# A change to a kernel

A Trainium2 kernel in raw Bass. Each change is traced through the code before it is run; then its result is given, and at the end why.

## The inputs

From the reference program:

~~~python
kernel_name = 'mk_prb_d1_jaxref_r4_f2f730'
~~~

The reference program's inputs, by name, type and shape:

~~~text
L0_attn_x: float32 [16, 512, 256]
L0_attn_Wq: float32 [256, 256]
L0_attn_Wk: float32 [256, 256]
L0_attn_Wv: float32 [256, 256]
L0_attn_Wo: float32 [256, 256]
L0_ffn_router_w: float32 [32, 256]
L0_ffn_router_bias: float32 [32]
L0_ffn_gate_w: float32 [32, 128, 256]
L0_ffn_up_w: float32 [32, 128, 256]
L0_ffn_down_w: float32 [32, 256, 128]
L0_ffn_sgate_w: float32 [512, 256]
L0_ffn_sup_w: float32 [512, 256]
L0_ffn_sdown_w: float32 [256, 512]
~~~

## The kernel

This version passes the check below. Parts that the changes do not touch are left out, as marked.

~~~python
from contextlib import ExitStack
import numpy as np
import concourse.bass as bass
from concourse import mybir
F32 = mybir.dt.float32
BF16 = mybir.dt.bfloat16
I32 = mybir.dt.int32
U32 = mybir.dt.uint32
ALU = mybir.AluOpType
ACT = mybir.ActivationFunctionType
AX = mybir.AxisListType
P = 128
BATCH, SEQ, D = 16, 512, 256
NT = SEQ // P
KC = D // P
NH, DH = 16, 16
NG, GH = 4, 4
E, TOPK, HE, HS = 32, 4, 128, 512
NM = HS // P
TOKENS = BATCH * SEQ
NPART = 3
Q_PART = [0, 0, 0, 1, 1, 2]
K_PART = [0, 1, 2, 0, 1, 0]
NSTACK = len(Q_PART)
KROWS = NSTACK * DH
MROWS = KROWS + NPART
# ... lines 27 to 35 left out
MAX_UNITS = [(0, 0, 4, 4), (1, 0, 4, 2), (2, 0, 2, 1), (2, 2, 2, 1), (3, 0, 2, 1), (3, 2, 2, 1)]
NU1 = len(MAX_UNITS)
NU2 = GH + 1
# ... lines 39 to 108 stand in the diff
    table = nc.dram_tensor("table", (TABLE, 2), I32, kind="Internal").ap()
    y_dram = nc.dram_tensor("y_dram", (TOKENS * TOPK, D), F32, kind="Internal").ap()
    ctx = ExitStack()
    with ctx:
        def sb(name, shape, dt=F32, where=None):
            return (where or ctx).enter_context(nc.sbuf_tensor(name, shape, dt))
        def sem(name):
            return ctx.enter_context(nc.semaphore(name))
# ... lines 117 to 119 left out
        counts = sb("counts", [P, E])
        ps_g = [ctx.enter_context(nc.psum_tensor(f"ps_g{i}", [P, 512], F32)) for i in range(3)]
        ps_u = [ctx.enter_context(nc.psum_tensor(f"ps_u{i}", [P, 2, 512], F32)) for i in range(2)]
# ... lines 123 to 127 left out
def phase_a(nc, sb_, sem, ident, identb, iota_e, counts, ps_g, ps_u, ps_av, x, wqkvr, wo, wgu_s, wd_s, bias,
            rope_cos, rope_sin, values, sum_dram, table):
    stack = ExitStack()
    with stack:
# ... lines 132 to 136 left out
        w_d = sb("w_d", [P, NM, D])
# ... lines 138 to 142 left out
        before = sb("before", [P, P], BF16)
# ... lines 144 to 151 left out
        xn = sb("xn", [P, NT, D])
        xn_t = sb("xn_t", [P, KC, SEQ])
# ... lines 154 to 158 left out
        q_t = sb("q_t", [P, NPART, KC, SEQ], BF16)
        k_t = sb("k_t", [P, NPART, KC, SEQ], BF16)
        v_new = sb("v_new", [P, NT, D])
        logits = sb("logits", [P, NT, E])
        q_st = sb("q_st", [P, NH, SEQ], BF16)
# ... lines 164 to 168 left out
        neg_t = sb("neg_t", [NPART * GH, 2, SEQ], BF16)
        probs = [sb(f"probs{i}", [P, NU2, 1024]) for i in range(2)]
        av = sb("av", [P, SEQ])
        rden = sb("rden", [P, NT, GH])
        attn = sb("attn", [P, NT, D])
        attn_t = sb("attn_t", [P, KC, SEQ])
        th = sb("th", [P, 2, SEQ])
        gth = sb("gth", [P, SEQ])
        hid = sb("hid", [P, NM, SEQ])
# ... lines 178 to 192 left out
        slotf = sb("slotf", [P, NT * TOPK])
        slot = sb("slot", [P, NT * TOPK], I32)
        dest_f = sb("dest_f", [P, NT * TOPK])
        entry = sb("entry", [P, NT * TOPK, 2], I32)
# ... lines 197 to 203 stand in the diff
        scattered = sem("scattered")
        xn_ready, parts_ready, v_placed = sem("xn_ready"), sem("parts_ready"), sem("v_placed")
        v_ready = sem("v_ready")
        passed_pool, passed_dve, passed_sp = sem("passed_pool"), sem("passed_dve"), sem("passed_sp")
        neg_parts, tanh_done, av_out, exps, chosen_ready = \
            sem("neg_parts"), sem("tanh_done"), sem("av_out"), sem("exps"), sem("chosen_ready")
        pe = {n: sem("pe_" + n) for n in ("xT", "qk", "vr", "qT", "kT", "gate", "up", "s1", "negT", "s2", "av", "avT",
                                          "aT", "sum", "rank")}
        dve_front, dve_chain, pool_chain, ex_ready, rope1 = \
            sem("dve_front"), sem("dve_chain"), sem("pool_chain"), sem("ex_ready"), sem("rope1")
        STACK_DMAS = NSTACK * 2
        SCATTERS = 2 * 16 * NT * TOPK
        def done(name, b, k):
            return b * TIMES[name] + k + 1
# ... lines 218 to 234 stand in the diff
            def link(self, b, ins, apart=False):
                ins.then_inc(self.s, 1)
                self.k = self.k % self.per + 1
                self.eng.wait_ge(self.s, b * self.per + self.k)
                if apart:
                    hold(self.eng, self.passed)
            def closed(self):
                assert self.k == self.per, (self.k, self.per)
        @block.sync
        def _(sp):
            sp.dma_start(w_qkvr[:, :, :], wqkvr.rearrange("(c p) n -> p c n", p=P)).then_inc(weights, 16)
            sp.dma_start(cos[:, :, :], rope_cos.rearrange("(t p) c -> p t c", p=P)).then_inc(weights, 16)
            sp.dma_start(sin[:, :, :], rope_sin.rearrange("(t p) c -> p t c", p=P)).then_inc(weights, 16)
            sp.dma_start(bias_bc[:, :], bias.partition_broadcast(P)).then_inc(weights, 16)
            sp.dma_start(w_gu[:, :, :], wgu_s.rearrange("(c p) n -> p c n", p=P)).then_inc(weights, 16)
            sp.dma_start(w_d[:, :, :], wd_s.rearrange("(c p) n -> p c n", p=P)).then_inc(weights, 16)
            sp.dma_start(w_o[:, :, :], wo.rearrange("(c p) n -> p c n", p=P)).then_inc(weights, 16)
            def tokens(dram, b):
                return dram[bass.ds(b * SEQ, SEQ), :].rearrange("(t p) d -> p t d", p=P)
            def stack_rows(nb, step, env):
                sp.wait_ge(S["q_t"], done("q_t", nb, NT - 1))
                sp.wait_ge(S["k_t"], done("k_t", nb, NT - 1))
                for c in range(KC):
                    if not env[3]:
                        sp.wait_ge(pe["s2"], nb * NG * NU2 - (KC - 1 - c) * 2 * NU2)
                    for dst, src, which in ((q_st, q_t, Q_PART), (k_st, k_t, K_PART)):
                        for s in range(NSTACK):
                            sp.dma_start(dst[DH * s:DH * (s + 1), 8 * c:8 * c + 8, :],
                                         src[:, which[s], c, :]
                                         ).then_inc(stacked[c], 16)
# ... lines 265 to 271 stand in the diff
                    if env[0].get((("xT", 0), 0)):
                        x_load(b + 1)
# ... lines 274 to 282 stand in the diff
                    sp.dma_start(tokens(sum_dram, b), osum[:, :, :]).then_inc(sum_out, 16)
            sp.dma_start(xin[:, :, :], tokens(x, 0)).then_inc(x_in, 16)
            sp.wait_ge(inited, 1)
# ... lines 286 to 292 stand in the diff
            blank = probs[0][:, :, :].rearrange("p u n -> p (u n)")[:, 0:2 * TABLE // P].bitcast(I32)
            chain = Chain(pool, pool_chain, 4 * NT, passed_pool)
            made = [0]
# ... lines 296 to 327 left out
            def qkv(nb, step, env):
                t = step[1]
                pool.wait_ge(S["rope"], done("rope", nb, t))
                chain.link(nb, pool.tensor_tensor(rqk[:], rp1[:, t % 2, :], rp2[:, t % 2, :], ALU.add))
                if not (env[3] and t < 2):
                    pool.wait_ge(pe["kT"], NT * nb + t - 1)
                hold(pool, passed_pool)
                chain.link(nb, pool.tensor_copy(parts[:, t % 2, 0, :], rqk[:]))
                pool.wait_ge(parts_ready, NT * nb + t)
                chain.link(nb, pool.tensor_tensor(rres[:], rqk[:], parts[:, t % 2, 0, :], ALU.subtract), apart=True)
                chain.link(nb, pool.tensor_copy(parts[:, t % 2, 1, :], rres[:]))
                pool.tensor_tensor(parts[:, t % 2, 2, :], rres[:], parts[:, t % 2, 1, :],
                                   ALU.subtract).then_inc(parts_ready, 1)
# ... lines 341 to 363 stand in the diff
            def xT(nb, step, env):
                t, bank = step[1], env[0][step, 0][0]
                act.wait_ge(pe["xT"], NT * nb + t + 1)
                if t == 0 and not env[3]:
                    act.wait_ge(pe["up"], NM * nb)
                nc.scalar.activation(xn_t[:, :, t * P:(t + 1) * P],
# ... lines 370 to 376 stand in the diff
                    if not env[3]:
                        act.wait_ge(chosen_ready, nb)
                nc.scalar.activation(v_new[:, t, :], ps_g[bank][:, 0:D], ACT.Copy).then_inc(v_ready, 1)
                nc.scalar.activation(logits[:, t, :], ps_g[bank][:, D:D + E], ACT.Copy).then_inc(S["logits"], 1)
            def partsT(nb, step, env):
                t = step[1]
                for k, (dst, p_, n) in enumerate(((q_t, "qT", "q_t"), (k_t, "kT", "k_t"))):
                    bank = env[0][step, k][0]
                    act.wait_ge(pe[p_], NT * nb + t + 1)
                    if t == 0 and k == 0:
                        for c in range(KC):
                            act.wait_ge(stacked[c], 16 * STACK_DMAS * nb)
                    nc.scalar.activation(
# ... lines 390 to 396 stand in the diff
                    act.wait_ge(S["hidden"], done("hidden", b, m - 2))
                else:
# ... lines 399 to 415 stand in the diff
                _, g, u = step
                act.wait_ge(pe["s2"], NG * NU2 * b + NU2 * g + u + 1)
                if u == 0:
                    act.wait_ge(pe["av"], NG * b + (g - 1 if g >= 2 else 0))
                nc.scalar.activation(probs[g % 2][:, u, :], ps_u[env[1][step][0]][:, :, :].rearrange("p a n -> p (a n)"),
                                     ACT.Exp, scale=SCALE).then_inc(S["probs"], 1)
            def out_av(b, step, env):
                g = step[1]
                act.wait_ge(pe["av"], NG * b + g + 1)
                act.wait_ge(pe["avT"], NG * b + g)
                nc.scalar.activation(av[:, :], ps_av[:, :], ACT.Copy).then_inc(av_out, 1)
            def aT(b, step, env):
                p_, bank = step[1], env[0][step, 0][0]
                act.wait_ge(pe["aT"], 2 * b + p_ + 1)
                act.wait_ge(pe["sum"], 2 * b)
# ... lines 431 to 447 stand in the diff
                    ins = nc.vector.bn_stats(stats[:, t, :], xin[:, t, :])
                front.link(nb, ins, apart=True)
                for t in range(NT):
# ... lines 451 to 468 stand in the diff
                                            ALU.mult).then_inc(xn_ready, 1)
            def qkv(nb, step, env):
                t, bank = step[1], env[0][step, 0][0]
                dve.wait_ge(pe["qk"], NT * nb + t + 1)
                if not (env[3] and t < 2):
                    dve.wait_ge(parts_ready, NT * nb + t - 1)
                def halves(a):
                    return a.rearrange("p (g s c) -> p g s c", g=2 * KC, s=2)
                nc.vector.tensor_tensor(rp1[:, t % 2, :].rearrange("p (g c) -> p g c", c=P),
                                        ps_g[bank][:, :].rearrange("p (g c) -> p g c", c=P),
                                        cos[:, t:t + 1, :].broadcast_to([P, 2 * KC, P]), ALU.mult).then_inc(rope1, 1)
                nc.vector.tensor_tensor(halves(rp2[:, t % 2, :]), halves(ps_g[bank][:, :])[:, :, ::-1, :],
                                        sin[:, t:t + 1, :].rearrange("p o (s c) -> p o s c", s=2
                                                                     ).broadcast_to([P, 2 * KC, 2, P // 2]), ALU.mult
# ... lines 483 to 497 stand in the diff
                i, h0, nh, per_bank = MAX_UNITS[u]
                ps = ps_u[env[1][step][0]]
                n = (i + 1) * P
                if u == 0:
                    dve.wait_ge(neg_parts, NG * b + max(0, g - 1))
                dve.wait_ge(pe["s1"], NG * NU1 * b + NU1 * g + u + 1)
# ... lines 504 to 507 left out
                nc.vector.tensor_reduce(neg[:, g % 2, i, h0:h0 + nh], src, AX.X, ALU.max, negate=True
                                        ).then_inc(S["row_max"], 1)
            def negsplit(b, step, env):
# ... lines 511 to 520 left out
            def avT(b, step, env):
                g, bank = step[1], env[0][step, 0][0]
                ps = ps_g[bank][:, :].rearrange("p (t h c) -> p t h c", t=NT, c=2 * DH)
                dve.wait_ge(pe["avT"], NG * b + g + 1)
                dve.wait_ge(pe["aT"], 2 * b)
                dve.wait_ge(S["attn"], NG * b + g)
                back.link(b, nc.vector.reciprocal(rden[:], ps[:, :, :, DH]))
                nc.vector.tensor_tensor(
                    attn[:, :, g * GH * DH:(g + 1) * GH * DH].rearrange("p t (h c) -> p t h c", c=DH),
# ... lines 530 to 536 stand in the diff
                    dve.wait_ge(sum_out, 16 * b)
                nc.vector.tensor_tensor(osum[:, 2 * p_:2 * p_ + 2, :],
                                        ps_u[u][:, p_, :].rearrange("p (t n) -> p t n", t=2),
                                        xres[:, 2 * p_:2 * p_ + 2, :], ALU.add).then_inc(S["sums"], 1)
            def route(b, step, env):
                dve.wait_ge(S["logits"], done("logits", b, NT - 1))
                dve.wait_ge(exps, b)
# ... lines 544 to 546 left out
                    ins = nc.vector.max(top_v[:, t, :], lg[:, t, :])
                back.link(b, ins, apart=True)
                for t in range(NT):
# ... lines 550 to 556 stand in the diff
                    top_f[:].rearrange("p t (j o) -> p (t j) o", o=1).broadcast_to([P, NT * TOPK, E]), ALU.is_equal))
                dve.wait_ge(pe["rank"], b)
                with nc.allow_low_precision(reason="zeros and ones are exact"):
                    nc.vector.tensor_reduce(chosen[:], onehot[:].rearrange("p t j e -> p t e j"), AX.X, ALU.add
                                            ).then_inc(chosen_ready, 1)
                top1 = top_v[:, :, 0:1]
# ... lines 563 to 572 stand in the diff
                def bc(a):
                    return a.rearrange("p (t o) -> p t o", o=1).broadcast_to([P, NT, TOPK])
                back.link(b, nc.vector.tensor_tensor(pr4[:], exo[:, :, E:E + TOPK], bc(zs[:, 1, :]), ALU.mult))
                back.link(b, nc.vector.tensor_reduce(zs[:, 2, :], pr4[:], AX.X, ALU.add))
                back.link(b, nc.vector.tensor_scalar(zs[:, 2, :], zs[:, 2, :], 1e-12, None, ALU.max))
# ... lines 578 to 588 stand in the diff
                back.link(b, ins)
                back.link(b, nc.vector.tensor_reduce(slotf[:], onehot[:].rearrange("p t j e -> p (t j) e"), AX.X,
# ... lines 591 to 602 stand in the diff
            def bank_of(step, k, env):
# ... lines 604 to 627 stand in the diff
                ps = bank_of(step, 0, env)
                pe_.wait_ge(xn_ready, NT * nb + t + 1)
# ... lines 630 to 644 stand in the diff
                for k, name in enumerate(("qT", "kT")):
                    ps = bank_of(step, k, env)[:, :].bitcast(BF16)
                    for a in range(NPART * KC):
                        lo = D * k + P * (a % KC)
# ... lines 649 to 663 stand in the diff
                ps = unit_of(step, env)
                if u == 0 and g % 2 == 0:
                    pe_.wait_ge(stacked[g // 2], 16 * STACK_DMAS * (b + 1))
# ... lines 667 to 676 left out
                ins.then_inc(pe["s1"], 1)
            def negT(b, step, env):
                g = step[1]
                ps = bank_of(step, 0, env)[:, :].bitcast(BF16)
                pe_.wait_ge(neg_parts, NG * b + g + 1)
                for t in range(NT):
                    ins = nc.tensor.transpose(ps[0:NPART * GH, t * P:(t + 1) * P],
                                              neg_p[:, g % 2, t, :, :].rearrange("p a h -> p (a h)"), identb[:])
                ins.then_inc(pe["negT"], 1)
            def s2(b, step, env):
# ... lines 687 to 693 stand in the diff
                else:
                    pieces = [(j // 2, (j % 2) * 2 * P, 2, GH * g + j) for j in range(GH)]
                    masks = [(0, 2 * P, 2), (1, 2 * P, 2)]
# ... lines 697 to 711 left out
            def av_(b, step, env):
# ... lines 713 to 718 left out
                for kt in range(NT):
                    n = SEQ - kt * P
                    for j in range(GH):
                        if kt == 2:
                            rhs = pr[:, GH, j * 2 * P:j * 2 * P + n]
                        else:
                            lo = {0: 0, 1: SEQ, 3: SEQ + 3 * P}[kt]
                            rhs = pr[:, j, lo:lo + n]
                        ins = nc.tensor.matmul(ps_av[2 * DH * j:2 * DH * (j + 1), kt * P:SEQ],
                                               v_pad[:, kt, GH * g + j, :], rhs, start=(kt == 0), stop=(kt == NT - 1),
                                               skip_group_check=True)
                ins.then_inc(pe["av"], 1)
            def avT(b, step, env):
                g = step[1]
                ps = bank_of(step, 0, env)
                pe_.wait_ge(av_out, NG * b + g + 1)
                for t in range(NT):
                    ins = nc.tensor.transpose(ps[:, t * P:(t + 1) * P], av[:, t * P:(t + 1) * P], ident[:])
                ins.then_inc(pe["avT"], 1)
            def aT(b, step, env):
                p_ = step[1]
                ps = bank_of(step, 0, env)
                pe_.wait_ge(S["attn"], done("attn", b, NG - 1))
                for t in range(2):
                    for c in range(KC):
                        lo = (t * KC + c) * P
# ... lines 745 to 760 stand in the diff
                        ins = nc.tensor.matmul(ps[:, p_, (t % 2) * D:(t % 2 + 1) * D], attn_t[:, c, t * P:(t + 1) * P],
                                               w_o[:, c, :], start=False, stop=(c == KC - 1), skip_group_check=True)
                ins.then_inc(pe["sum"], 1)
            def rank(b, step, env):
                ps = bank_of(step, 0, env)
                pe_.wait_ge(chosen_ready, b + 1)
                ch = chosen[:].rearrange("p t e -> p (t e)")
                nc.tensor.matmul(ps[:, 0:NT * E], before[:], ch, start=True, stop=False, skip_group_check=True)
                for k in range(1, NT):
                    nc.tensor.matmul(ps[:, k * E:NT * E], ones[:], ch[:, 0:(NT - k) * E], start=False, stop=False,
                                     skip_group_check=True)
                for k in range(NT):
                    ins = nc.tensor.matmul(ps[:, NT * E:(NT + 1) * E], ones[:], ch[:, k * E:(k + 1) * E], start=False,
                                           stop=(k == NT - 1), skip_group_check=True)
# ... lines 775 to 781 stand in the diff
    stack = ExitStack()
    with stack:
# ... lines 784 to 786 left out
        w_d = sb("we_d", [P, E, D])
# ... lines 788 to 814 left out
        ws, plan, plan_pe, ready = sem("ws"), sem("plan"), sem("plan_pe"), sem("ready")
# ... lines 816 to 838 left out
        def _(sp):
            sp.wait_ge(filled, 16 * E)
            sp.wait_ge(ready, 1)
            def stage(n, k, first):
                if k % 4:
                    return
                _, places = nc.values_load_multi_w_load_instructions(
# ... lines 846 to 1000 left out
            def link(ins):
                n_[0] += 1
                ins.then_inc(dchain, 1)
                dve.wait_ge(dchain, n_[0])
# ... lines 1005 to 1064 left out
    stack = ExitStack()
# ... lines 1066 to 1147 left out
~~~

## The check

Each version is built for the chip and then run in the instruction-level simulator with its race detector on. The run must end, and the outputs must be finite and agree with the reference within bounds. A version can fail by a data race, a semaphore race, a deadlock, NaN or inf, wrong values, a read of memory that it has not written, or a refusal by the build. The simulator fills memory that was never written with NaN and refuses most reads of bytes that still belong to an earlier tile.

## Change 1, to the kernel above

~~~diff
--- before.py
+++ after.py
@@ -39,70 +39,55 @@
 def hold(eng, passed):
     eng.sem_inc(passed, 1)
 def attention_steps(with_next):
-    s = [("ffn", 0), ("ffn", 1)]
-    s += [("s1", 0, 0), ("s1", 0, 1), ("route",), ("s1", 0, 2), ("ffn", 2), ("s1", 0, 3), ("s1", 0, 4), ("s1", 0, 5),
-          ("negsplit", 0)]
-    s += [("ffn", 3), ("negT", 0), ("s1", 1, 0), ("s1", 1, 1), ("rank",)]
-    if with_next:
-        s += [("ln",)]
-    nxt = {1: [], 2: [], 3: [], 4: []}
-    if with_next:
-        nxt = {1: [("xT", 0), ("xT", 1), ("xT", 2), ("xT", 3)],
-               2: [("qkv", 0), ("qkv", 1)], 3: [("partsT", 0), ("qkv", 2)],
-               4: [("partsT", 1), ("qkv", 3)]}
+    def nxt(*steps):
+        return list(steps) if with_next else []
+    s = [("route",), ("gate", 0), ("s1", 0, 0), ("up", 0), ("s1", 0, 1), ("gate", 1), ("exps",), ("s1", 0, 2), ("up", 1),
+         ("rank",), ("s1", 0, 3), ("rankA",), ("gate", 2), ("s1", 0, 4), ("up", 2), ("s1", 0, 5), ("negsplit", 0)]
+    fill = {
+        1: [[("up", 3), ("rankB",)], [("copy",)] + nxt(("lnA",)), nxt(("lnB",)) + [("rankC",)], [("scat", 0)] + nxt(("lnC",)),
+            nxt(("xT", 0), ("xT", 1), ("xT", 2), ("xT", 3)), nxt(("qk", 0)), nxt(("vr", 0))],
+        2: [[("av", 0)], nxt(("qk", 1)), [("avT", 0)] + nxt(("vr", 1)), [("scat", 1)], nxt(("qk", 2)), nxt(("vr", 2)),
+            nxt(("partsT", 0))],
+        3: [[("av", 1)], nxt(("qk", 3)), [("avT", 1)] + nxt(("vr", 3)), [], nxt(("partsT", 1)), [],
+            nxt(("partsT", 2))],
+    }
     for g in range(1, NG):
-        if g > 1:
-            s += [("s1", g, 0), ("negT", g - 1), ("s1", g, 1)]
-        fill = list(nxt[g])
+        f = fill[g]
+        if g == 1:
+            s += [("gate", 3)]
+        s += [("negT", g - 1), ("s1", g, 0)] + f[0] + [("s1", g, 1)] + f[1]
         for u in range(2, NU1):
-            s += [("s1", g, u)]
-            if u == 3 and fill:
-                s += [fill.pop(0)]
-            s += [("s2", g - 1, u - 2)]
-            if u == 2 and g > 1:
-                s += [("av", g - 2)]
-            if u == 4 and fill:
-                s += [fill.pop(0)]
-            if u == 4 and g > 1:
-                s += [("avT", g - 2)]
-        s += [("negsplit", g), ("s2", g - 1, 4)] + fill
-    s += nxt[4][:1]
-    s += [("negT", NG - 1), ("av", NG - 2)] + nxt[4][1:] + [("s2", NG - 1, 0), ("s2", NG - 1, 1), ("avT", NG - 2),
-          ("s2", NG - 1, 2), ("s2", NG - 1, 3), ("s2", NG - 1, 4)]
-    if with_next:
-        s += [("partsT", 2)]
-    s += [("av", NG - 1), ("down",)]
-    if with_next:
-        s += [("partsT", 3), ("stack",)]
-    s += [("avT", NG - 1), ("aT", 0), ("aT", 1), ("oproj", 0), ("oproj", 1)]
+            s += [("s1", g, u), ("s2", g - 1, u - 2)] + f[u]
+        s += [("negsplit", g), ("s2", g - 1, 4)] + f[6]
+    s += [("av", 2), ("negT", 3)] + nxt(("partsT", 3), ("stack",)) + [("scat", 2), ("scat", 3), ("down", 0), ("s2", 3, 0), ("avT", 2),
+          ("s2", 3, 1), ("s2", 3, 2), ("s2", 3, 3), ("s2", 3, 4), ("down", 1), ("av", 3), ("down", 2), ("avT", 3), ("down", 3),
+          ("aT", 0), ("aT", 1), ("oproj", 0), ("oproj", 1)]
     return s
-FIRST_STEPS = [("ln",)] + [("xT", t) for t in range(NT)] + [("qkv", 0), ("qkv", 1)] + \
-    [("partsT", 0), ("qkv", 2), ("partsT", 1), ("qkv", 3), ("partsT", 2), ("partsT", 3), ("stack",)]
-BANKS_OF = {"ffn": ("hidden", "hidden"), "negT": ("neg_t",), "avT": ("attn",), "xT": ("xn_t",), "qkv": ("rope", "logits"),
-            "partsT": ("q_t", "k_t"), "aT": ("attn_t",), "rank": ("slots",)}
-NEXT_STEPS = ("ln", "xT", "qkv", "partsT", "stack")
+FIRST_STEPS = [("lnA",), ("lnB",), ("lnC",)] + [("xT", t) for t in range(NT)] + \
+    [("qk", 0), ("vr", 0), ("qk", 1), ("vr", 1), ("partsT", 0), ("qk", 2), ("vr", 2), ("partsT", 1), ("qk", 3),
+     ("vr", 3), ("partsT", 2), ("partsT", 3), ("stack",)]
+BANKS_OF = {"gate": ("hidden",), "up": ("hidden",), "negT": ("neg_t",), "avT": ("attn",), "xT": ("xn_t",), "qk": ("rope",),
+            "vr": ("logits",), "partsT": ("q_t", "k_t"), "aT": ("attn_t",), "rank": ("ranked",)}
+NEXT_STEPS = ("lnA", "lnB", "lnC", "xT", "qk", "vr", "partsT", "stack")
 TIMES = {"hidden": NM, "neg_t": NG, "attn": NG, "xn_t": NT, "rope": NT, "logits": NT, "q_t": NT, "k_t": NT,
-         "attn_t": 2, "slots": 1, "row_max": NG * NU1, "probs": NG * NU2, "sums": 2}
-def bank_plan(steps, nbanks=3):
-    plan, last, seen, n = {}, [None] * nbanks, {}, 0
+         "attn_t": 2, "ranked": 1, "row_max": NG * NU1, "probs": NG * NU2, "sums": 2}
+def plans(steps, last_banks, last_units):
+    banks, units, last_banks, last_units = {}, {}, list(last_banks), list(last_units)
+    nb = nu = 0
     for step in steps:
+        idx, ahead = step[1] if len(step) > 1 else 0, int(step[0] in NEXT_STEPS)
         for k, name in enumerate(BANKS_OF.get(step[0], ())):
-            b = n % nbanks
-            n += 1
-            plan[step, k] = (b, last[b])
-            idx = step[1] if len(step) > 1 else 0
-            last[b] = (name, idx, step[0] in NEXT_STEPS)
-    return plan
-def unit_plan(steps):
-    plan, last, n = {}, [None, None], 0
-    for step in steps:
-        if step[0] in ("s1", "s2", "down"):
-            u = n % 2
-            n += 1
-            plan[step] = (u, last[u])
-            last[u] = {"s1": lambda: ("row_max", step[1] * NU1 + step[2]), "s2": lambda: ("probs", step[1] * NU2 + step[2]),
-                       "down": lambda: ("sums", 1)}[step[0]]()
-    return plan
+            banks[step, k] = (nb, last_banks[nb])
+            last_banks[nb] = (name, idx, ahead)
+            nb = (nb + 1) % len(last_banks)
+        if step[0] in ("s1", "s2") or step == ("down", 0):
+            units[step] = (nu, last_units[nu])
+            last_units[nu] = {"s1": ("row_max", idx * NU1 + step[-1], 0), "s2": ("probs", idx * NU2 + step[-1], 0),
+                              "down": ("sums", 1, 0)}[step[0]]
+            nu = (nu + 1) % len(last_units)
+    return banks, units, last_banks, last_units
+def one_later(last):
+    return [u and (u[0], u[1], u[2] - 1) for u in last]
 def block_kernel(nc, x, wqkvr, wo, wgu_s, wd_s, bias, wgu_e, wd_e, rope_cos, rope_sin, out):
     values = nc.dram_tensor("values", (E * REGION, D), F32, kind="Internal").ap()
     sum_dram = nc.dram_tensor("sum_dram", (TOKENS, D), F32, kind="Internal").ap()
@@ -197,7 +182,7 @@
         xs = sb("xs", [P, NT, D])
         S = {n: sem(n) for n in TIMES}
         consts, weights, inited, table_set = sem("consts"), sem("weights"), sem("inited"), sem("table_set")
-        copied = sem("copied")
+        xs_ready, slots = sem("xs_ready"), sem("slots")
         x_in, x_res, sum_out = sem("x_in"), sem("x_res"), sem("sum_out")
         stacked = [sem("stacked0"), sem("stacked1")]
         neg_rows = [sem("neg_rows0"), sem("neg_rows1")]
@@ -218,17 +203,19 @@
         block = stack.enter_context(nc.Block())
         body = attention_steps(True)
         tail = attention_steps(False)
-        def run(eng, handlers, per=None):
-            def steps(order, b, nb, first):
-                bp, up = bank_plan(order), unit_plan(order)
+        def run(eng, handlers):
+            def steps(order, b, nb, first, last_banks, last_units):
+                bp, up, lb, lu = plans(order, last_banks, last_units)
                 for step in order:
                     if step[0] in handlers:
                         handlers[step[0]](nb if step[0] in NEXT_STEPS else b, step, (bp, up, b, first))
-            steps(FIRST_STEPS, 0, 0, True)
-            steps(body, 0, 1, False)
+                return lb, lu
+            lb, lu = steps(FIRST_STEPS, 0, 0, True, [None] * 3, [None] * 2)
+            lb, lu = steps(body, 0, 1, False, one_later(lb), lu)
+            lb, lu = one_later(lb), one_later(lu)
             with eng.Fori(1, BATCH - 1) as b:
-                steps(body, b, b + 1, False)
-            steps(tail, BATCH - 1, None, False)
+                assert (lb, lu) == tuple(map(one_later, steps(body, b, b + 1, False, lb, lu)))
+            steps(tail, BATCH - 1, None, False, lb, lu)
         class Chain:
             def __init__(self, eng, s, per, passed):
                 self.eng, self.s, self.per, self.passed, self.k = eng, s, per, passed, 0
@@ -265,7 +252,7 @@
             def x_load(nb):
                 sp.wait_ge(xn_ready, NT * nb)
                 sp.dma_start(xin[:, :, :], tokens(x, nb)).then_inc(x_in, 16)
-            def ffn(b, step, env):
+            def gate(b, step, env):
                 if step[1] == 0:
                     sp.wait_ge(S["sums"], 2 * b)
                     sp.dma_start(xres[:, :, :], tokens(x, b)).then_inc(x_res, 16)
@@ -274,9 +261,8 @@
             def neg_store(b, step, env):
                 g = step[1]
                 sp.wait_ge(S["neg_t"], done("neg_t", b, g))
-                for p_ in range(NPART):
-                    sp.dma_start(q_st[KROWS + p_:KROWS + p_ + 1, GH * g:GH * g + GH, :],
-                                 neg_t[GH * p_:GH * p_ + GH, g % 2, :]).then_inc(neg_rows[g % 2], 16)
+                sp.dma_start(q_st[KROWS:MROWS, GH * g:GH * g + GH, :],
+                             neg_t[:, g % 2, :]).then_inc(neg_rows[g % 2], 16)
             def store(b, step, env):
                 if step[1] == 1:
                     sp.wait_ge(S["sums"], 2 * b + 2)
@@ -286,7 +272,7 @@
             sp.dma_start(table.rearrange("(p r) c -> p (r c)", p=P),
                          probs[0][:, :, :].rearrange("p u n -> p (u n)")[:, 0:2 * TABLE // P].bitcast(I32)
                          ).then_inc(table_set, 16)
-            run(sp, {"stack": stack_rows, "ffn": ffn, "negT": neg_store, "oproj": store})
+            run(sp, {"stack": stack_rows, "gate": gate, "negT": neg_store, "oproj": store})
             sp.wait_ge(sum_out, 16 * BATCH)
         @block.gpsimd
         def _(pool):
@@ -341,23 +327,24 @@
                 if t == NT - 1:
                     chain.closed()
             def place_v(b, step, env):
-                if step[1] == 1:
+                if step[1] == 0:
                     pool.wait_ge(v_ready, NT * (b + 1))
                     pool.wait_ge(pe["av"], NG * b)
                     hold(pool, passed_pool)
                     pool.tensor_copy(v_pad[:, :, :, 0:DH], v_new[:].rearrange("p t (h r) -> p t h r", r=DH)
                                      ).then_inc(v_placed, 1)
             def scatter(b, step, env):
-                pool.wait_ge(copied, b + 1)
-                pool.wait_ge(S["slots"], b + 1)
+                t = step[1]
+                pool.wait_ge(xs_ready, NT * b + NT)
+                pool.wait_ge(slots, b + 1)
                 hold(pool, passed_pool)
-                for k in range(NT * TOPK):
+                for k in range(TOPK * t, TOPK * (t + 1)):
                     pool.indirect_dma_start(table[:, :], bass.IndirectOffsetOnAxis(ap=slot[:, k:k + 1], axis=0),
                                             entry[:, k, :], None).then_inc(scattered, 16)
                     pool.indirect_dma_start(values[:, :], bass.IndirectOffsetOnAxis(ap=slot[:, k:k + 1], axis=0),
                                             xs[:, k // TOPK, :], None).then_inc(scattered, 16)
             pool.wait_ge(table_set, 16)
-            run(pool, {"qkv": qkv, "ffn": place_v, "rank": scatter})
+            run(pool, {"qk": qkv, "up": place_v, "scat": scatter})
             pool.wait_ge(scattered, SCATTERS * BATCH)
         @block.scalar
         def _(act):
@@ -370,7 +357,7 @@
                                      ps_g[bank][:, 0:D].rearrange("p (c n) -> p c n", c=KC), ACT.Copy
                                      ).then_inc(S["xn_t"], 1)
             def qkv(nb, step, env):
-                t, bank = step[1], env[0][step, 1][0]
+                t, bank = step[1], env[0][step, 0][0]
                 act.wait_ge(pe["vr"], NT * nb + t + 1)
                 if t == 0:
                     act.wait_ge(v_placed, nb)
@@ -390,7 +377,7 @@
                         dst[:, :, :, t * P:(t + 1) * P].rearrange("p a c n -> p (a c) n"),
                         ps_g[bank][:, :].bitcast(BF16)[:, 0:NPART * D].rearrange("p (a n) -> p a n", n=P), ACT.Copy
                     ).then_inc(S[n], 1)
-            def ffn(b, step, env):
+            def gate(b, step, env):
                 m = step[1]
                 act.wait_ge(pe["gate"], NM * b + m + 1)
                 if m >= 2:
@@ -399,17 +386,18 @@
                     act.wait_ge(S["hidden"], NM * b)
                 nc.scalar.activation(th[:, m % 2, :], ps_g[env[0][step, 0][0]][:, :], ACT.Tanh, scale=0.5
                                      ).then_inc(tanh_done, 1)
-                if m == 0:
-                    act.wait_ge(xn_ready, NT * (b + 1))
-                    act.wait_ge(scattered, SCATTERS * b)
-                    nc.scalar.activation(xs[:], xn[:], ACT.Copy).then_inc(copied, 1)
+            def copy(b, step, env):
+                act.wait_ge(xn_ready, NT * (b + 1))
+                act.wait_ge(scattered, SCATTERS * b)
+                for t in range(NT):
+                    nc.scalar.activation(xs[:, t, :], xn[:, t, :], ACT.Copy).then_inc(xs_ready, 1)
             def negT(b, step, env):
                 g, bank = step[1], env[0][step, 0][0]
                 act.wait_ge(pe["negT"], NG * b + g + 1)
                 if g >= 2:
-                    act.wait_ge(neg_rows[g % 2], 16 * NPART * (2 * b + g // 2))
+                    act.wait_ge(neg_rows[g % 2], 16 * (2 * b + g // 2))
                 else:
-                    act.wait_ge(neg_rows[g % 2], 16 * NPART * 2 * b)
+                    act.wait_ge(neg_rows[g % 2], 16 * 2 * b)
                 nc.scalar.activation(neg_t[:, g % 2, :], ps_g[bank][:, :].bitcast(BF16)[0:NPART * GH, 0:SEQ],
                                      ACT.Copy).then_inc(S["neg_t"], 1)
             def s2(b, step, env):
@@ -431,17 +419,17 @@
                 nc.scalar.activation(
                     attn_t[:, :, 2 * p_ * P:2 * (p_ + 1) * P].rearrange("p c (t n) -> p t c n", t=2),
                     ps_g[bank][:, :].rearrange("p (t c n) -> p t c n", t=2, c=KC), ACT.Copy).then_inc(S["attn_t"], 1)
-            def rank(b, step, env):
+            def exponentials(b, step, env):
                 act.wait_ge(ex_ready, b + 1)
                 nc.scalar.activation(exo[:, :, :], ex[:, :, :], ACT.Exp).then_inc(exps, 1)
             act.wait_ge(table_set, 16)
-            run(act, {"xT": xT, "qkv": qkv, "partsT": partsT, "ffn": ffn, "negT": negT, "s2": s2, "av": out_av, "aT": aT,
-                      "rank": rank})
+            run(act, {"xT": xT, "vr": qkv, "partsT": partsT, "gate": gate, "copy": copy, "negT": negT, "s2": s2,
+                      "av": out_av, "aT": aT, "exps": exponentials})
         @block.vector
         def _(dve):
-            front = Chain(dve, dve_front, 2 + 3 + 3 * 4, passed_dve)
-            back = Chain(dve, dve_chain, NM + 3 * NG + NG + 6 + 13, passed_dve)
-            def ln(nb, step, env):
+            front = Chain(dve, dve_front, 2 + 3 + 3 * 3, passed_dve)
+            back = Chain(dve, dve_chain, NM + 3 * NG + NG + 6 + 12, passed_dve)
+            def ln_a(nb, step, env):
                 dve.wait_ge(x_in, 16 * (nb + 1))
                 dve.wait_ge(xn_ready, NT * nb)
                 for t in range(NT):
@@ -451,18 +439,20 @@
                     ins = nc.vector.bn_aggr(mv[:, t, :], stats[:, t, :])
                 front.link(nb, ins)
                 front.link(nb, nc.vector.tensor_scalar(ve[:], mv[:, :, 1], EPS, None, ALU.add))
+            def ln_b(nb, step, env):
                 front.link(nb, nc.vector.tensor_scalar(rs_t[:].bitcast(I32), ve[:].bitcast(I32), 1, None,
                                                        ALU.arith_shift_right))
                 front.link(nb, nc.vector.tensor_scalar(rs[:].bitcast(I32), rs_t[:].bitcast(I32), -1.0, MAGIC,
                                                        ALU.mult, ALU.add))
-                for _ in range(4):
+                for _ in range(3):
                     front.link(nb, nc.vector.scalar_tensor_tensor(out=rs_t[:], in0=rs[:], scalar=-0.5, in1=rs[:],
                                                                   op0=ALU.mult, op1=ALU.mult))
                     front.link(nb, nc.vector.tensor_tensor(rs_t[:], rs_t[:], ve[:], ALU.mult))
                     front.link(nb, nc.vector.scalar_tensor_tensor(out=rs[:], in0=rs_t[:], scalar=1.5, in1=rs[:],
                                                                   op0=ALU.add, op1=ALU.mult))
                 front.closed()
-                dve.wait_ge(copied, nb)
+            def ln_c(nb, step, env):
+                dve.wait_ge(xs_ready, NT * nb)
                 dve.wait_ge(pe["xT"], NT * nb)
                 for t in range(NT):
                     nc.vector.tensor_scalar(xn[:, t, :], xin[:, t, :], mv[:, t, 0:1], rs[:, t:t + 1], ALU.subtract,
@@ -483,15 +473,16 @@
                                         ).then_inc(S["rope"], 1)
             def ffn(b, step, env):
                 m = step[1]
+                (g_bank, _), (u_bank, _) = env[0][("gate", m), 0], env[0][step, 0]
                 dve.wait_ge(tanh_done, NM * b + m + 1)
                 dve.wait_ge(S["hidden"], NM * b + m)
                 back.link(b, nc.vector.scalar_tensor_tensor(out=gth[:], in0=th[:, m % 2, :], scalar=1.0,
-                                                            in1=ps_g[env[0][step, 0][0]][:, :], op0=ALU.add,
+                                                            in1=ps_g[g_bank][:, :], op0=ALU.add,
                                                             op1=ALU.mult))
                 dve.wait_ge(pe["up"], NM * b + m + 1)
                 dve.wait_ge(pe["sum"], 2 * b)
                 nc.vector.scalar_tensor_tensor(out=hid[:, m, :], in0=gth[:], scalar=0.5,
-                                               in1=ps_g[env[0][step, 1][0]][:, :], op0=ALU.mult, op1=ALU.mult
+                                               in1=ps_g[u_bank][:, :], op0=ALU.mult, op1=ALU.mult
                                                ).then_inc(S["hidden"], 1)
             def s1(b, step, env):
                 _, g, u = step
@@ -530,7 +521,7 @@
                     ps[:, :, :, 0:DH], rden[:].rearrange("p t (h o) -> p t h o", o=1).broadcast_to([P, NT, GH, DH]),
                     ALU.mult).then_inc(S["attn"], 1)
             def oproj(b, step, env):
-                p_, u = step[1], env[1][("down",)][0]
+                p_, u = step[1], env[1][("down", 0)][0]
                 dve.wait_ge(pe["sum"], 2 * b + p_ + 1)
                 if p_ == 0:
                     dve.wait_ge(x_res, 16 * (b + 1))
@@ -550,7 +541,6 @@
                     ins = nc.vector.max_index(top_i[:, t, :], top_v[:, t, :], lg[:, t, :])
                 back.link(b, ins)
                 back.link(b, nc.vector.tensor_copy(top_f[:], top_i[:, :, 0:TOPK]))
-                dve.wait_ge(scattered, SCATTERS * b)
                 back.link(b, nc.vector.tensor_tensor(
                     onehot[:].rearrange("p t j e -> p (t j) e"),
                     iota_e[:].rearrange("p (o e) -> p o e", o=1).broadcast_to([P, NT * TOPK, E]),
@@ -563,10 +553,10 @@
                 nc.vector.tensor_tensor(ex[:, :, 0:E], lg[:], top1.broadcast_to([P, NT, E]), ALU.subtract)
                 nc.vector.tensor_tensor(ex[:, :, E:E + TOPK], top_v[:, :, 0:TOPK],
                                         top1.broadcast_to([P, NT, TOPK]), ALU.subtract).then_inc(ex_ready, 1)
+                dve.wait_ge(S["ranked"], b)
                 back.link(b, nc.vector.tensor_tensor(base[:], counts[:], region[:], ALU.add))
-            def rank(b, step, env):
-                bank = env[0][step, 0][0]
-                dve.wait_ge(S["slots"], b)
+            def rank_a(b, step, env):
+                dve.wait_ge(scattered, SCATTERS * b)
                 dve.wait_ge(exps, b + 1)
                 back.link(b, nc.vector.tensor_reduce(zs[:, 0, :], exo[:, :, 0:E], AX.X, ALU.add))
                 back.link(b, nc.vector.reciprocal(zs[:, 1, :], zs[:, 0, :]))
@@ -578,11 +568,16 @@
                 back.link(b, nc.vector.reciprocal(zs[:, 3, :], zs[:, 2, :]))
                 back.link(b, nc.vector.tensor_tensor(
                     entry[:, :, 1].bitcast(F32).rearrange("p (t j) -> p t j", t=NT), pr4[:], bc(zs[:, 3, :]), ALU.mult))
+            def rank_b(b, step, env):
+                bank = env[0][("rank",), 0][0]
+                dve.wait_ge(slots, b)
                 dve.wait_ge(pe["rank"], b + 1)
                 ps = ps_g[bank][:, 0:NT * E].rearrange("p (t e) -> p t e", t=NT)
                 back.link(b, nc.vector.tensor_tensor(
                     pos[:], ps, base[:].rearrange("p (o e) -> p o e", o=1).broadcast_to([P, NT, E]), ALU.add))
-                back.link(b, nc.vector.tensor_tensor(counts[:], counts[:], ps_g[bank][:, NT * E:(NT + 1) * E], ALU.add))
+                nc.vector.tensor_tensor(counts[:], counts[:], ps_g[bank][:, NT * E:(NT + 1) * E], ALU.add
+                                        ).then_inc(S["ranked"], 1)
+            def rank_c(b, step, env):
                 for t in range(NT):
                     ins = nc.vector.tensor_tensor(onehot[:, t, :, :], onehot[:, t, :, :],
                                                   pos[:, t:t + 1, :].broadcast_to([P, TOPK, E]), ALU.mult)
@@ -591,12 +586,12 @@
                                                      ALU.add))
                 back.link(b, nc.vector.tensor_copy(entry[:, :, 0], dest_f[:]))
                 back.link(b, nc.vector.tensor_scalar(dest_f[:], dest_f[:], float(SEQ * TOPK), None, ALU.add))
-                nc.vector.tensor_copy(slot[:], slotf[:]).then_inc(S["slots"], 1)
+                nc.vector.tensor_copy(slot[:], slotf[:]).then_inc(slots, 1)
             dve.wait_ge(consts, N_CONSTS)
             dve.wait_ge(weights, 16 * 7)
             nc.vector.tensor_scalar(region[:], iota_e[:], float(REGION), None, ALU.mult)
-            run(dve, {"ln": ln, "qkv": qkv, "ffn": ffn, "s1": s1, "negsplit": negsplit, "avT": avT, "oproj": oproj,
-                      "route": route, "rank": rank})
+            run(dve, {"lnA": ln_a, "lnB": ln_b, "lnC": ln_c, "qk": qkv, "up": ffn, "s1": s1, "negsplit": negsplit,
+                      "avT": avT, "oproj": oproj, "route": route, "rankA": rank_a, "rankB": rank_b, "rankC": rank_c})
             back.closed()
         @block.tensor
         def _(pe_):
@@ -604,24 +599,15 @@
                 bp, up, b, first = env
                 bank, prev = bp[step, k]
                 if prev is not None:
-                    name, idx, nxt = prev
-                    pe_.wait_ge(S[name], done(name, b + 1 if nxt and not first else b, idx))
-                elif not first:
-                    for name, n in TIMES.items():
-                        if name in ("xn_t", "rope", "logits", "q_t", "k_t"):
-                            pe_.wait_ge(S[name], n * (b + 1))
-                        elif name in ("hidden", "neg_t", "attn", "attn_t", "slots"):
-                            pe_.wait_ge(S[name], n * b)
+                    name, idx, ahead = prev
+                    pe_.wait_ge(S[name], done(name, b + ahead - int(first), idx))
                 return ps_g[bank]
             def unit_of(step, env):
                 bp, up, b, first = env
                 unit, prev = up[step]
                 if prev is not None:
-                    name, idx = prev
-                    pe_.wait_ge(S[name], done(name, b, idx))
-                else:
-                    for name in ("row_max", "probs", "sums"):
-                        pe_.wait_ge(S[name], TIMES[name] * b)
+                    name, idx, ahead = prev
+                    pe_.wait_ge(S[name], done(name, b + ahead - int(first), idx))
                 return ps_u[unit]
             def xT(nb, step, env):
                 t = step[1]
@@ -630,15 +616,16 @@
                 for c in range(KC):
                     ins = nc.tensor.transpose(ps[:, c * P:(c + 1) * P], xn[:, t, c * P:(c + 1) * P], ident[:])
                 ins.then_inc(pe["xT"], 1)
-            def qkv(nb, step, env):
-                t = step[1]
-                pe_.wait_ge(S["xn_t"], done("xn_t", nb, t))
-                for k, (name, lo, n) in enumerate((("qk", 0, 2 * D), ("vr", 2 * D, D + E))):
-                    ps = bank_of(step, k, env)
+            def project(name, lo, n):
+                def handler(nb, step, env):
+                    t = step[1]
+                    pe_.wait_ge(S["xn_t"], done("xn_t", nb, t))
+                    ps = bank_of(step, 0, env)
                     for c in range(KC):
                         ins = nc.tensor.matmul(ps[:, 0:n], xn_t[:, c, t * P:(t + 1) * P], w_qkvr[:, c, lo:lo + n],
                                                start=(c == 0), stop=(c == KC - 1))
                     ins.then_inc(pe[name], 1)
+                return handler
             def partsT(nb, step, env):
                 t = step[1]
                 pe_.wait_ge(parts_ready, NT * nb + t + 1)
@@ -649,15 +636,16 @@
                         ins = nc.tensor.transpose(ps[:, a * P:(a + 1) * P], parts[:, t % 2, a // KC, lo:lo + P],
                                                   identb[:])
                     ins.then_inc(pe[name], 1)
-            def ffn(b, step, env):
-                m = step[1]
-                for k, name in enumerate(("gate", "up")):
-                    ps = bank_of(step, k, env)
+            def hidden_part(name, k):
+                def handler(b, step, env):
+                    m = step[1]
+                    ps = bank_of(step, 0, env)
                     for c in range(KC):
                         lo = HS * k + P * m
                         ins = nc.tensor.matmul(ps[:, :], w_gu[:, c, lo:lo + P], xn_t[:, c, :], start=(c == 0),
                                                stop=(c == KC - 1))
                     ins.then_inc(pe[name], 1)
+                return handler
             def s1(b, step, env):
                 _, g, u = step
                 i, h0, nh, per_bank = MAX_UNITS[u]
@@ -687,7 +675,7 @@
                 _, g, u = step
                 ps = unit_of(step, env)
                 if u == 0:
-                    pe_.wait_ge(neg_rows[g % 2], 16 * NPART * (2 * b + g // 2 + 1))
+                    pe_.wait_ge(neg_rows[g % 2], 16 * (2 * b + g // 2 + 1))
                 if u < GH:
                     pieces = [(0, 0, 0, GH * g + u), (1, 0, 1, GH * g + u), (1, 3 * P, 3, GH * g + u)]
                     masks = [(0, SEQ, 1), (1, 3 * P, 2)]
@@ -745,16 +733,17 @@
                         ins = nc.tensor.transpose(ps[:, lo:lo + P], attn[:, 2 * p_ + t, c * P:(c + 1) * P], ident[:])
                 ins.then_inc(pe["aT"], 1)
             def down(b, step, env):
-                ps = unit_of(step, env)
-                pe_.wait_ge(S["hidden"], done("hidden", b, NM - 1))
-                for t in range(NT):
-                    for m in range(NM):
-                        nc.tensor.matmul(ps[:, t // 2, (t % 2) * D:(t % 2 + 1) * D], hid[:, m, t * P:(t + 1) * P],
-                                         w_d[:, m, :], start=(t % 2 == 0 and m == 0), stop=False,
-                                         skip_group_check=True)
+                t = step[1]
+                if t == 0:
+                    unit_of(step, env)
+                    pe_.wait_ge(S["hidden"], done("hidden", b, NM - 1))
+                ps = ps_u[env[1][("down", 0)][0]]
+                for m in range(NM):
+                    nc.tensor.matmul(ps[:, t // 2, (t % 2) * D:(t % 2 + 1) * D], hid[:, m, t * P:(t + 1) * P],
+                                     w_d[:, m, :], start=(t % 2 == 0 and m == 0), stop=False, skip_group_check=True)
             def oproj(b, step, env):
                 p_ = step[1]
-                ps = ps_u[env[1][("down",)][0]]
+                ps = ps_u[env[1][("down", 0)][0]]
                 pe_.wait_ge(S["attn_t"], done("attn_t", b, p_))
                 for t in (2 * p_, 2 * p_ + 1):
                     for c in range(KC):
@@ -775,7 +764,8 @@
                 ins.then_inc(pe["rank"], 1)
             pe_.wait_ge(consts, N_CONSTS)
             pe_.wait_ge(weights, 16 * 7)
-            run(pe_, {"xT": xT, "qkv": qkv, "partsT": partsT, "ffn": ffn, "s1": s1, "negT": negT, "s2": s2, "av": av_,
+            run(pe_, {"xT": xT, "qk": project("qk", 0, 2 * D), "vr": project("vr", 2 * D, D + E), "partsT": partsT,
+                      "gate": hidden_part("gate", 0), "up": hidden_part("up", 1), "s1": s1, "negT": negT, "s2": s2, "av": av_,
                       "avT": avT, "aT": aT, "down": down, "oproj": oproj, "rank": rank})
 def phase_bcd(nc, sb_, sem, ident, iota_e, counts, ps_g, ps_u, ps_av, wgu_e, wd_e, values, sum_dram, table, y_dram,
               out):
~~~

### Trace

1. The diff, hunk by hunk.
 - `attention_steps` is a new order: `gate`/`up` replace `ffn`; `ln` and `rank` are split; `qkv` becomes `qk`/`vr`; `copy`, `exps` and `scat` are new; `down` is four steps, with `("down", 0)` before `("s2", 3, 0)`.
 - `plans` merges the bank and unit plans (3 `ps_g`, 2 `ps_u`) and carries the last users over from body to body.
 - Semaphores: `copied` becomes `xs_ready`; `slots` is split from the new `S["ranked"]`.
 - `run` passes `lb`, `lu`, with `one_later`.
 - SP: `gate` instead of `ffn`; the neg rows go in one DMA, 16 counts instead of 48.
 - Pool: `place_v` on `up` 0, `scatter` per t.
 - ACT: separate `copy` (four activations into `xs`) and `exponentials`.
 - DVE: ln in three parts with 3 Newton rounds, rank in three parts, `scattered` wait moved to `rank_a`.
 - PE: waits come from the plans alone; `project`, `hidden_part`, `down` per t.

2. Neg rows. Does `dma_start(q_st[KROWS:MROWS, GH*g:GH*g+GH, :], neg_t[:, g % 2, :])` place the right rows? The destination is [3, 4, 512], the source [12, 512]: 6144 elements each. Source partition 4p+j maps to row 96+p, head 4g+j, as before. The unchanged stack DMA likewise pairs [16, 8, 512] with [128, 512]. Each semaphore receives two DMAs a batch: g=2 waits in PE for 16*(2b+2), and ACT's g=2 write waits for 16*(2b+1). Only one DMA per semaphore is in flight, because ACT's wait precedes the `neg_t` write that leads to the next. Closed.

3. Order of a body, by hand. Opening: `route`, `gate0`, `s1 0,0`, `up0`, ..., `negsplit 0`. g=1: `gate3`, `negT0`, `s1 1,0`, `up3`, `rankB`, `s1 1,1`, `copy`, `lnA`, then s1/s2 pairs with `lnB`, `rankC`, `scat0`, `lnC`, the four `xT`, `qk0`, `vr0`. g=2 and g=3 continue with `av`, `avT` and the projections. End: `av2`, `negT3`, `partsT3`, `stack`, `scat2`, `scat3`, `down0`, `s2 3,0`, `avT2`, `s2 3,1` to `s2 3,4`, `down1`, `av3`, `down2`, `avT3`, `down3`, `aT0`, `aT1`, `oproj0`, `oproj1`.

4. Are the `ps_g` banks consistent across bodies? Allocations per body: gate 4, up 4, negT 4, avT 4, xT 4, qk 4, vr 4, partsT 8, aT 2, rank 1 = 39. Each call restarts at `nb = 0`, but `prev` comes from the carried list, so restart does no harm. `one_later` lowers `ahead` by one, which makes `done(name, b + ahead, idx)` refer to the earlier body. FIRST_STEPS runs at nb=0 with `first` true: an ahead entry gives 0+1-1 = 0. The assertion in `run` compares two plans of the same order, and every bank and unit is used in each. Closed.

5. Gate bank: DVE's `ffn`, now at `up`, reads both the gate and the up bank, and both are released by `("hidden", m)`, incremented by the later of the two reads. `back.link` waits for the first. Closed.

6. Routing. `counts` is read by `base` after `S["ranked"] >= b`; the rank bank is released by `ranked`, after the `pos` link and on the `counts` instruction itself. `entry` is first written in `rank_a`, after `scattered >= SCATTERS*b`; `slot` is written later still. `onehot` is not an operand of the scatters. Removing the link on `counts` takes one from `back`, matching 13 to 12. `front` has 5 links before Newton, then 3*3 = 14, matching `2 + 3 + 3 * 3`. Closed.

7. `xs` and `xn`. `copy` waits `xn_ready` 4(b+1) and `scattered`; `ln_c` for nb=b+1 waits `xs_ready` 4(b+1) before rewriting `xn`. Each scatter waits `xs_ready` 4b+4, all four activations. Closed.

8. SP's `stack`. For c=1 it waits `pe["s2"] >= 20(b+1)`, all of this body's s2 units. SP has issued the store for `negT3` already, since that step precedes `stack`. So `stack` waiting on `s2 3,*` is not by itself a cycle. Closed, provided PE finishes those units.

9. Does PE finish them? Units: `ps_u` has two entries, and `last_units` starts as `[None] * 2`. `plans` toggles `nu` on every s1, on every s2 and on `("down", 0)`. Call the unit given to `("down", 0)` U. The code then sets
 `last_units[nu] = ... "down": ("sums", 1, 0)`
 and toggles. `("s2", 3, 0)` gets the other unit. `avT2` takes no unit. `("s2", 3, 1)` therefore gets U again, with `prev = ("sums", 1, 0)`.

10. What does `unit_of` emit for `("s2", 3, 1)`? `pe_.wait_ge(S[name], done(name, b + ahead - int(first), idx))`. At b=0 in the body, `first` is False and `ahead` 0: `done("sums", 0, 1)` = 0*2 + 1 + 1 = 2. Middle trip b=7: 16. Tail, b=15: 32.

11. Who raises `sums` to 2 at b=0? Only DVE's `oproj`, by `.then_inc(S["sums"], 1)`, once for `p_` 0 and once for 1. Before each it does `dve.wait_ge(pe["sum"], 2 * b + p_ + 1)`. `pe["sum"]` is incremented in PE's `oproj`, the last steps of the body. Those come after `("s2", 3, 1)` in PE's own stream. Could PE reach them first? A wait in the stream blocks what follows it on that engine, and the Trainium skill gives TensorE matmuls as starting in program order; only weight loads are pulled ahead. So PE waits for `sums >= 2` while `sums` stays 0.

12. Could the count be met otherwise? No earlier step increments `sums`; FIRST_STEPS has no `oproj`. The toggle parity is irrelevant: with two units the second allocation after a step in the same body always returns to its unit. Before the change `("down",)` followed every s2, so its unit was not requested again until the next body. The wait is also not spurious: U holds the down-projection sums until `oproj` adds to them and DVE reads them.

13. Does the build or an earlier step fail first? The remaining early steps in PE order have their producers ahead of them: `s2 2,0` needs `av0`, `s2 3,0` needs `av1`, and ACT's `av` for g=2 needs `avT1`; all precede. `down0` waits `hidden` 4(b+1), from `up3` early in g=1. No new unordered access was met on the way; left-out lines in `s2` and `av_` stay unjudged.

14. Forecast: in the first body PE stops at `("s2", 3, 1)` for `sums >= 2`, DVE, ACT and SP then stop behind it (SP's `stack` c=1 also waits for `s2`). This is certain on every schedule, so the run should not end: a deadlock.

Verdict before the run: it deadlocks (chance of passing: 3 in 100).

### Result

The version deadlocked.

~~~text
DeadlockException: Deadlock detected!
simulate(): machine quiescent with 14 timeline(s) still parked — deadlock:
  Core 0: PE waits for DVE, DVE waits for PE.
  The program has branches, so an instruction said to be still to come may never run.
  Core 0: PE is stuck at I-2521 (Matmult, kernel.py:645): ranked (Sem109) is 0 and must be >= 1. DVE I-1499 (TensorTensor, kernel.py:578) would add 1, but comes 7 instructions after I-1487, where DVE is stuck; 2 more instructions would add to it.
  Core 0: DVE is stuck at I-1487 (TensorReduce, kernel.py:499): pe_s1 (Sem146) is 6 and must be >= 7. PE I-2534 (Matmult, kernel.py:662) would add 1, but comes 11 instructions after I-2521, where PE is stuck; 65 more instructions would add to it.
  Core 0: ACT is stuck at I-899 (EventSemaphore, just before kernel.py:387): pe_gate (Sem144) is 3 and must be >= 4. PE I-2522 (Matmult, kernel.py:645) would add 1, but comes 1 instruction after I-2521, where PE is stuck; 8 more instructions would add to it.
  Core 0: PL is stuck at I-343 (EventSemaphore, just before kernel.py:342): xs_ready (Sem117) is 0 and must be >= 4. ACT I-906 (Activation, kernel.py:393) would add 1, but comes 5 instructions after I-899, where ACT is stuck; 11 more instructions would add to it.
  Core 0: SP is stuck at I-93 (DMACopy, kernel.py:264): neg_t (Sem101) is 0 and must be >= 1. ACT I-903 (Activation, kernel.p
~~~

## Trying a fix

PE's `ranked` >= 1 is the bank wait of `("gate", 3)`: the printed takes are gate0 0, up0 1, gate1 2, up1 0, rank 1, gate2 2, up2 0, gate3 1. Bank 1 is released by `rankB`, which DVE reaches only after `("s1", 1, 0)`, where it needs `pe_s1` 7; PE raises that after gate3. ACT's `pe_gate` 4, Pool's `xs_ready` 4 and SP's `neg_t` 1 follow; SP's line is cut. The new order put `rankB` in `fill[1][0]`. A repair can put the release ahead of the request: `rankB` before gate3 keeps the bank rotation. The same slip stands at `("down", 0)`: the second later take, `("s2", 3, 1)`, waits for `sums` 2 from `oproj`. At most one take may follow, so `down` 0 moves to just before `("s2", 3, 4)`.

~~~diff
--- before.py
+++ after.py
@@ -45,5 +45,5 @@
          ("rank",), ("s1", 0, 3), ("rankA",), ("gate", 2), ("s1", 0, 4), ("up", 2), ("s1", 0, 5), ("negsplit", 0)]
     fill = {
-        1: [[("up", 3), ("rankB",)], [("copy",)] + nxt(("lnA",)), nxt(("lnB",)) + [("rankC",)], [("scat", 0)] + nxt(("lnC",)),
+        1: [[("up", 3)], [("copy",)] + nxt(("lnA",)), nxt(("lnB",)) + [("rankC",)], [("scat", 0)] + nxt(("lnC",)),
             nxt(("xT", 0), ("xT", 1), ("xT", 2), ("xT", 3)), nxt(("qk", 0)), nxt(("vr", 0))],
         2: [[("av", 0)], nxt(("qk", 1)), [("avT", 0)] + nxt(("vr", 1)), [("scat", 1)], nxt(("qk", 2)), nxt(("vr", 2)),
@@ -55,11 +55,11 @@
         f = fill[g]
         if g == 1:
-            s += [("gate", 3)]
+            s += [("rankB",), ("gate", 3)]
         s += [("negT", g - 1), ("s1", g, 0)] + f[0] + [("s1", g, 1)] + f[1]
         for u in range(2, NU1):
             s += [("s1", g, u), ("s2", g - 1, u - 2)] + f[u]
         s += [("negsplit", g), ("s2", g - 1, 4)] + f[6]
-    s += [("av", 2), ("negT", 3)] + nxt(("partsT", 3), ("stack",)) + [("scat", 2), ("scat", 3), ("down", 0), ("s2", 3, 0), ("avT", 2),
-          ("s2", 3, 1), ("s2", 3, 2), ("s2", 3, 3), ("s2", 3, 4), ("down", 1), ("av", 3), ("down", 2), ("avT", 3), ("down", 3),
+    s += [("av", 2), ("negT", 3)] + nxt(("partsT", 3), ("stack",)) + [("scat", 2), ("scat", 3), ("s2", 3, 0), ("avT", 2),
+          ("s2", 3, 1), ("s2", 3, 2), ("s2", 3, 3), ("down", 0), ("s2", 3, 4), ("down", 1), ("av", 3), ("down", 2), ("avT", 3), ("down", 3),
           ("aT", 0), ("aT", 1), ("oproj", 0), ("oproj", 1)]
     return s
~~~

DVE now reaches `rankB` with only `("s1", 0, 5)` and earlier PE work required, so gate3's wait is met. After `("down", 0)` only `("s2", 3, 4)` takes a unit, the other one; the next request for the sums unit falls in the following body. Chain counts stay: 12 rank links, and 45 unit takes a body. Recounted bank releases all precede their requests, in the tail too. The remaining risk is a race or deadlock that rests on left-out lines. Chance of passing: 77 in 100.

The patched version passed the check.

The run confirms that the two moves together end the deadlock with right values; it tested neither move alone, and the patched version was not run on a chip. The patch cures the fault: both releases now come within reach. Only the order of steps changes, and `plans` derives the wait of every reused bank and unit from the new order. `rankB` no longer runs behind `("up", 3)`, and `("down", 0)` no longer stands ahead of `("s2", 3, 0)`.

## Why change 1 failed

The rule comes from `plans` and `bank_of`: a rotating bank may be requested again only where its last user's release can be reached without a later step of the requesting engine. Before the change, `("rank",)` followed the last `ffn` of its body, so no gate or up in that body could inherit its bank.

The second fault has the same rule for units, in `unit_of`: after `("down", 0)` the body may take at most one unit before `oproj`. Formerly `("down",)` followed every s2.

A chip would hang too: the cycle lies in the program's semaphore waits, and the Trainium skill has matmuls start in program order, with only weight loads pulled ahead.

The trace in hindsight. The outcome was reached by a wrong cause: a later wait was blamed. Step 13 passed the failure by: "The remaining early steps in PE order have their producers ahead of them" is false for gate 3, whose bank 1 needs `ranked` 1 from `rank_b`, behind DVE's `("s1", 1, 0)`. Step 14, "in the first body PE stops at `("s2", 3, 1)`", is false: PE stops at gate 3. Step 4 checked carry-over of the banks but never dealt them out.

Steps 9 to 12 found a second deadlock that holds in the code. The failing run did not reach it, as PE stops earlier. The patched version lacks it, because its new order leaves only `("s2", 3, 4)` to take a unit after `("down", 0)` in the body.

To carry over. When a step order that drives rotating PSUM banks or units is rewritten, deal out every bank and unit by hand; for each reuse check that the releasing engine reaches its increment without needing a later step of the waiting engine.
